# A change to a kernel

A Trainium2 kernel in Tile for eight cores. Each change is traced through the code before it is run; then its result is given, and at the end why.

## The inputs

From the reference program:

~~~python
kernel_name = 'mk_sandwich_d1_jaxref_r4_fad10a'
~~~

The reference program's inputs, by name, type and shape, before any split over the cores:

~~~text
L0_attn_x: bfloat16 [4, 1024, 256]
L0_attn_Wc_down: bfloat16 [256, 128]
L0_attn_Wq_up: bfloat16 [128, 256]
L0_attn_Wkv_up: bfloat16 [128, 32]
L0_attn_Wc_proj: bfloat16 [256, 256]
L0_ffn_centroids: bfloat16 [8, 256]
L0_ffn_ln_g: bfloat16 [8, 256]
L0_ffn_ln_b: bfloat16 [8, 256]
L0_ffn_W1: bfloat16 [8, 256, 1024]
L0_ffn_b1: bfloat16 [8, 1024]
L0_ffn_W2: bfloat16 [8, 1024, 256]
L0_ffn_b2: bfloat16 [8, 256]
~~~

## The kernel

This version passes the check below.

~~~python
import contextlib
import numpy as np
from concourse import mybir
import concourse.bass as bass
from concourse.libnrt import ArmIdentity
from concourse.kernels.custom_comms.operand import get_peer_info
dt = mybir.dt
AF = mybir.ActivationFunctionType
ALU = mybir.AluOpType
ET = mybir.EngineType
AX = mybir.AxisListType
F32, F16, BF = dt.float32, dt.float16, dt.bfloat16
EPS = 1e-5
GROUPS = [[0, 1], [2, 3]]
CAP = 64
NOV = 3
RANGE2 = 256.0
HIGH = 100000
def input_shard_spec():
    return {"L0_attn_x": (("core_a", "core_b"), None, None)}
def _tables():
    p = np.arange(128)
    ident = np.eye(128)
    upper = (p[:, None] < p[None, :]).astype(np.float64)
    ones = np.ones((128, 128))
    iota = np.tile(np.arange(896)[None], (128, 1))
    blocks = np.zeros((128, 512))
    for e in range(8):
        blocks[e, 64 * e:64 * e + 64] = 1
    cols = np.stack([p + 128 * s for s in range(5)] + [0 * p, 640 + (p % 64), 0 * p, 0 * p, 0 * p], 1)
    const_d = np.tile((512 - 64 - 64 * np.arange(8))[None], (128, 1))
    t16 = np.concatenate([ident, upper, ones, iota, blocks, cols, const_d, p[:, None]], 1).astype(np.float16)
    offs = {}
    o = 0
    for n, w in (("ident", 128), ("upper", 128), ("ones", 128), ("iota", 896), ("blocks", 512), ("cols", 10), ("const_d", 8), ("pcol", 1)):
        offs[n] = (o, w)
        o += w
    tok = np.array([2 * (i % 64) + i // 64 for i in range(128)])
    mask = np.stack([(tok[:, None] <= 2 * np.arange(64)[None] + a) for a in range(2)]).astype(np.float16) * np.float16(65504)
    tok2 = np.concatenate([tok, tok + 128])
    mask2 = np.stack([np.where(tok2[None] <= 2 * p[:, None] + a, 0.0, -1e30) for a in range(2)]).astype(np.float32)
    return t16, offs, mask, mask2
def kernel(tc, ins, outs):
    nc = tc.nc
    out = outs[0]
    x = ins["L0_attn_x"]
    t16, offs, mask_np, mask2_np = _tables()
    d_t16 = nc.inline_tensor(t16, name="k_t16")
    d_mask = nc.inline_tensor(mask_np, name="k_mask")
    d_mask2 = nc.inline_tensor(mask2_np, name="k_mask2")
    with contextlib.ExitStack() as es:
        cst = es.enter_context(tc.tile_pool(name="cst", bufs=1))
        wk = es.enter_context(tc.tile_pool(name="wk", bufs=2))
        pp = es.enter_context(tc.tile_pool(name="pp", bufs=13))
        ps_s = es.enter_context(tc.tile_pool(name="ps_s", bufs=2, space=bass.MemoryType.PSUM))
        ps_v = es.enter_context(tc.tile_pool(name="ps_v", bufs=1, space=bass.MemoryType.PSUM))
        ps_w = es.enter_context(tc.tile_pool(name="ps_w", bufs=2, space=bass.MemoryType.PSUM))
        pro_es = contextlib.ExitStack()
        pro = pro_es.enter_context(tc.tile_pool(name="pro", bufs=1))
        PV = ps_v.tile([128, 4, 256], F32, name="PV")
        def psum_s():
            return ps_s.tile([128, 2, 512], F32, name="s", tag="s")
        def psum_w(dtype=F32):
            return ps_w.tile([128, 512 if dtype == F32 else 1024], dtype, name="w", tag="w")
        xt = pro.tile([128, 4, 2, 256], BF, name="xt")
        def load_x(j, eng):
            eng.dma_start(out=xt[:, j], in_=x[0, 256 * j:256 * j + 256, :].rearrange("(p s) d -> p s d", s=2))
        T16 = cst.tile([128, t16.shape[1]], F16, name="T16")
        wc = cst.tile([128, 2, 128], BF, name="wc")
        wq = cst.tile([128, 256], BF, name="wq")
        wkv = cst.tile([128, 32], BF, name="wkv")
        load_x(0, nc.sync)
        load_x(1, nc.scalar)
        nc.scalar.dma_start(out=T16[:, 0:384], in_=d_t16[:, 0:384])
        nc.gpsimd.dma_start(out=wkv[:], in_=ins["L0_attn_Wkv_up"][:, :])
        nc.gpsimd.dma_start(out=wq[:], in_=ins["L0_attn_Wq_up"][:, :])
        nc.scalar.dma_start(out=wc[:], in_=ins["L0_attn_Wc_down"].rearrange("(k p) l -> p k l", p=128))
        nc.scalar.preload_act_table_set("natural_log_exp_and_others")
        load_x(2, nc.sync)
        load_x(3, nc.sync)
        pid = nc.partition_id([ET.PE, ET.SP])
        par = pid % 2
        mask = cst.tile([128, 64], F16, name="mask")
        xo = cst.tile([128, 4, 256], BF, name="xo")
        mask2 = pro.tile([128, 256], F32, name="mask2")
        wp = cst.tile([128, 2, 256], BF, name="wp")
        cen = cst.tile([8, 256], BF, name="cen")
        lng = cst.tile([128, 256], BF, name="lng")
        lnb = cst.tile([128, 256], BF, name="lnb")
        b2 = cst.tile([128, 256], BF, name="b2")
        b1 = cst.tile([128, 1024], BF, name="b1")
        W1 = cst.tile([128, 8, 2, 1024], BF, name="W1")
        W2 = cst.tile([128, 8, 8, 256], BF, name="W2")
        mhalf = cst.tile([128, 8], F32, name="mhalf")
        nc.gpsimd.memset(mhalf[:], -0.5)
        wqp = cst.tile([128, 16, 32], BF, name="wqp")
        wkp = cst.tile([128, 4, 32], BF, name="wkp")
        v_sb = cst.tile([128, 8, 32], F16, name="v_sb")
        def zero(t):
            nc.gpsimd.memset(t.bitcast(dt.uint32), 0)
        zero(wkp[:].rearrange("p r c -> p (r c)"))
        zero(wqp[:].rearrange("p r c -> p (r c)"))
        nc.gpsimd.tensor_copy(out=wkp[:, :, 0:16], in_=wkv[:, 0:16].unsqueeze(1).to_broadcast([128, 4, 16]))
        nc.gpsimd.tensor_copy(out=wqp[:, :, 0:16], in_=wq[:].rearrange("p (h d) -> p h d", h=16))
        zero(v_sb[:].rearrange("p r c -> p (r c)"))
        nc.gpsimd.memset(v_sb[:, :, 0:1], 1.0)
        for tile_ in (b2, lng, lnb, b1):
            zero(tile_[:])
        nc.sync.dma_start(out=mask[:], in_=d_mask[bass.ds(par, 1)].rearrange("o p c -> (o p) c"))
        nc.sync.dma_start(out=xo[:], in_=x[0].rearrange("(j p s) d -> s p j d", j=4, s=2)[bass.ds(par, 1)].rearrange("o p j d -> p (o j) d"))
        nc.sync.dma_start(out=wp[:], in_=ins["L0_attn_Wc_proj"].rearrange("(k p) n -> p k n", p=128))
        nc.sync.dma_start(out=cen[:], in_=ins["L0_ffn_centroids"][:, :])
        nc.sync.dma_start(out=T16[:, 384:], in_=d_t16[:, 384:])
        for dst, key in ((lng, "ln_g"), (lnb, "ln_b"), (b2, "b2"), (b1, "b1")):
            nc.sync.dma_start(out=dst[0:8], in_=ins["L0_ffn_" + key][:, :])
        for e in range(0, 8, 2):
            nc.sync.dma_start(out=W1[:, e:e + 2], in_=ins["L0_ffn_W1"][e:e + 2].rearrange("e (k p) f -> p e k f", p=128))
        for e in range(0, 8, 2):
            nc.sync.dma_start(out=W2[:, e:e + 2], in_=ins["L0_ffn_W2"][e:e + 2].rearrange("e (k p) d -> p e k d", p=128))
        nc.sync.dma_start(out=mask2[:], in_=d_mask2[bass.ds(par, 1)].rearrange("o p c -> (o p) c"))
        def tab(n, rows=128):
            o, w = offs[n]
            return T16[0:rows, o:o + w]
        ident, upper, ones = tab("ident"), tab("upper"), tab("ones")
        kbias = cst.tile([128, 1], F32, name="kbias")
        nc.vector.tensor_reduce(out=kbias[:], in_=ident.rearrange("p (r c) -> p r c", r=4)[:, :, 16:17].rearrange("p r c -> p (r c)"), axis=AX.X, op=ALU.add)
        sel32 = cst.tile([128, 1], F32, name="sel32")
        nc.vector.tensor_reduce(out=sel32[:], in_=ident.rearrange("p (r c) -> p r c", r=4)[:, :, 0:16], axis=AX.XY, op=ALU.add)
        sel = cst.tile([128, 1], BF, name="sel")
        nc.vector.tensor_copy(out=sel[:], in_=sel32[:])
        ident32 = cst.tile([128, 128], F32, name="ident32")
        nc.gpsimd.tensor_copy(out=ident32[:], in_=ident)
        identb = cst.tile([8, 8], BF, name="identb")
        nc.gpsimd.tensor_copy(out=identb[:], in_=T16[0:8, 0:8])
        xn = pro.tile([128, 4, 2, 256], F16, name="xn")
        xnT = pro.tile([128, 2, 4, 256], F16, name="xnT")
        latT = pro.tile([128, 4, 256], F16, name="latT")
        kT = cst.tile([128, 1024], F16, name="kT")
        qT = cst.tile([128, 4, 512], F16, name="qT")
        sqk = pro.tile([32, 1024], BF, name="sqk")
        sqq = pro.tile([128, 4, 512], BF, name="sqq")
        mv1 = cst.tile([128, 4, 2, 2], F32, name="mv1")
        rs1 = cst.tile([128, 4, 2], F32, name="rs1")
        latv = latT[:].rearrange("l j t -> l (j t)").rearrange("l (b c) -> l b c", c=128)
        def rsqrt(dst, src, on_act):
            if on_act:
                nc.scalar.activation(dst, src, AF.Ln)
                nc.scalar.activation(dst, dst, AF.Exp, scale=-0.5)
            else:
                n = src.shape[-1]
                nc.gpsimd.tensor_tensor(out=dst, in0=src, in1=mhalf[:, 0:n], op=ALU.pow)
        def copy(dst, src, on_act):
            if on_act:
                nc.scalar.copy(out=dst, in_=src)
            else:
                nc.vector.tensor_copy(out=dst, in_=src)
        def pro_stats(j, on_act):
            st = wk.tile([128, 2, 6], F32, name="st")
            for s in range(2):
                nc.vector.bn_stats(out=st[:, s], in_=xt[:, j, s])
            for s in range(2):
                nc.vector.bn_aggr(out=mv1[:, j, s], in_=st[:, s])
            nc.vector.tensor_scalar(rs1[:, j], mv1[:, j, :, 1], EPS, None, op0=ALU.add)
            rsqrt(rs1[:, j], rs1[:, j], on_act)
        def pro_norm(j):
            for s in range(2):
                nc.vector.tensor_scalar(xn[:, j, s], xt[:, j, s], mv1[:, j, s, 0:1], rs1[:, j, s:s + 1], op0=ALU.subtract, op1=ALU.mult)
        def pro_xT(j, act):
            pT = psum_w(F16)
            for k in range(2):
                for s in range(2):
                    nc.tensor.transpose(pT[:, (2 * k + s) * 128:(2 * k + s) * 128 + 128], xn[:, j, s, 128 * k:128 * k + 128], ident)
            for k in range(2):
                src = pT[:, 256 * k:256 * k + 256].rearrange("p (s h c) -> p h s c", s=2, h=2)
                dst = xnT[:, k, j].rearrange("p (h s c) -> p h s c", h=2, s=2)
                copy(dst, src, act and k == 0)
        def pro_lat(j, act):
            pl = psum_w()
            for k in range(2):
                nc.tensor.matmul(pl[:, 0:256], wc[:, k], xnT[:, k, j], start=(k == 0), stop=(k == 1))
            copy(latT[:, j], pl[:, 0:256], act)
        def pro_kv(j, act):
            pk = psum_w()
            nc.tensor.matmul(pk[:, 0:256], wkp[:].rearrange("p r c -> p (r c)"), latT[:, j], start=True, stop=True)
            for h in range(2):
                nc.tensor.matmul(pk[:, 256 + 16 * h:272 + 16 * h], latT[:, j, 128 * h:128 * h + 128], wkv[:, 16:32], start=True, stop=True)
            nc.vector.tensor_scalar(kT[:, 256 * j:256 * j + 256], pk[:, 0:256], kbias[:], None, op0=ALU.add)
            copy(v_sb[:, 2 * j:2 * j + 2, 1:17], pk[:, 256:288].rearrange("p (h c) -> p h c", h=2), act)
        def pro_q(jj, hg, act):
            pq = psum_w()
            for i in range(2):
                g = 2 * hg + i
                nc.tensor.matmul(pq[:, 256 * i:256 * i + 256], wqp[:, 4 * g:4 * g + 4].rearrange("p h c -> p (h c)"),
                                 latv[:, 4 * jj:4 * jj + 4, bass.ds(par * 64, 64)], start=True, stop=True)
            copy(qT[:, 2 * hg:2 * hg + 2, 256 * jj:256 * jj + 256], pq[:, 0:512].rearrange("p (g c) -> p g c", g=2), act)
        def squares_k():
            nc.vector.tensor_tensor(out=sqk[:], in0=kT[0:32], in1=kT[0:32], op=ALU.mult)
        def squares_q(jj):
            nc.vector.tensor_tensor(out=sqq[:, :, 256 * jj:256 * jj + 256], in0=qT[:, :, 256 * jj:256 * jj + 256], in1=qT[:, :, 256 * jj:256 * jj + 256], op=ALU.mult)
        def chunks(grp):
            q0, w = 128 * grp[0], 128 * len(grp)
            for kb in range(2 * grp[-1] + 2):
                c0 = max(q0, 64 * kb)
                n = q0 + w - c0
                gpc = 2 if n > 128 else 4
                for g0 in range(0, 4, gpc):
                    for rp in range(2):
                        yield kb, c0, n, gpc, g0, rp
        def score_exp(P, ch):
            kb, c0, n, gpc, g0, rp = ch
            sc = psum_s()
            for gi in range(gpc):
                for ri in range(2):
                    r = 2 * rp + ri
                    nc.tensor.matmul(sc[:, ri, gi * n:(gi + 1) * n], kT[32 * r:32 * r + 32, 128 * kb:128 * kb + 128],
                                     qT[32 * r:32 * r + 32, g0 + gi, c0:c0 + n], start=True, stop=True)
            nc.scalar.activation(P[:, :, 0:gpc * n], sc[:, :, 0:gpc * n], AF.Exp, scale=0.25)
        def newP():
            return pp.tile([128, 2, 512], F16, name="P", tag="P")
        def diag_mask(P, ch):
            kb, c0, n, gpc, g0, rp = ch
            if c0 == 64 * kb:
                pview = P[:, :, 0:gpc * n].rearrange("p r (g c) -> p r g c", g=gpc)
                nc.vector.tensor_tensor(out=pview[:, :, :, 0:64], in0=pview[:, :, :, 0:64],
                                        in1=mask[:].unsqueeze(1).unsqueeze(1).to_broadcast([128, 2, gpc, 64]), op=ALU.min)
        def add_values(pair, grp):
            q0 = 128 * grp[0]
            kb, c0, n, gpc, g0, _ = pair[0][1]
            for gi in range(gpc):
                g = g0 + gi
                for rp in range(2):
                    for ri in range(2):
                        r = 2 * rp + ri
                        nc.tensor.matmul(PV[32 * r:32 * r + 32, g, c0 - q0:c0 - q0 + n], v_sb[:, kb], pair[rp][0][:, ri, gi * n:(gi + 1) * n],
                                         start=(kb == 0 and g % 2 == 0), stop=(kb == 2 * grp[-1] + 1), skip_group_check=True)
        cT = cst.tile([128, 2, 8], BF, name="cT")
        gT = cst.tile([128, 2, 8], F32, name="gT")
        bT = cst.tile([128, 2, 8], F32, name="bT")
        def small_tables():
            pc = psum_w(BF)
            for k in range(2):
                for i, src in enumerate((cen, lng, lnb)):
                    nc.tensor.transpose(pc[:, 16 * i + 8 * k:16 * i + 8 * k + 8], src[0:8, 128 * k:128 * k + 128], identb[:])
            for i, dst in enumerate((cT, gT, bT)):
                nc.vector.tensor_copy(out=dst[:], in_=pc[:, 16 * i:16 * i + 16].rearrange("p (k e) -> p k e", k=2))
        def pairs(grp):
            chs = list(chunks(grp))
            return [(chs[i], chs[i + 1]) for i in range(0, len(chs), 2)]
        es.enter_context(tc.manual_schedule(engines={ET.PE}))
        for j in range(2):
            pro_stats(j, True)
        pro_norm(0)
        pro_norm(1)
        pro_xT(0, True)
        pro_xT(1, True)
        pro_lat(0, True)
        pro_lat(1, True)
        pro_kv(0, True)
        pro_q(0, 0, True)
        pro_kv(1, True)
        pro_q(0, 1, True)
        side = []
        for j in (2, 3):
            pro_stats(j, False)
            side.append(lambda j=j: (pro_norm(j), pro_xT(j, False)))
        for j in (2, 3):
            side.append(lambda j=j: pro_lat(j, False))
        for j in (2, 3):
            side.append(lambda j=j: pro_kv(j, False))
        side.append(lambda: (pro_q(1, 0, False), squares_k()))
        side.append(lambda: (pro_q(1, 1, False), squares_q(0), squares_q(1)))
        side.append(small_tables)
        pend = []
        for pair in pairs(GROUPS[0]):
            for ch in pair:
                P = newP()
                score_exp(P, ch)
                pend.append((P, ch))
                if side:
                    side.pop(0)()
        while side:
            side.pop(0)()
        pn = psum_w()
        for j in range(4):
            for g in range(4):
                nc.tensor.matmul(pn[:, j:j + 1], sqq[:, g, 128 * j:128 * j + 128], sel[:], start=(g == 0), stop=(g == 3))
        for kb in range(8):
            nc.tensor.matmul(pn[:, 4 + kb:5 + kb], sqk[:, 128 * kb:128 * kb + 128], sel[0:32], start=True, stop=True)
        nm = wk.tile([128, 2], F32, name="nm")
        nc.vector.tensor_reduce(out=nm[:, 0:1], in_=pn[:, 0:4], axis=AX.X, op=ALU.max)
        nc.vector.tensor_reduce(out=nm[:, 1:2], in_=pn[:, 4:12], axis=AX.X, op=ALU.max)
        pnt = psum_w()
        for i in range(2):
            nc.tensor.transpose(pnt[0:1, 128 * i:128 * i + 128], nm[:, i:i + 1], ident32[:])
        nmr = wk.tile([1, 2], F32, name="nmr")
        nc.vector.tensor_reduce(out=nmr[:], in_=pnt[0:1, 0:256].rearrange("p (a b) -> p a b", a=2), axis=AX.X, op=ALU.max)
        safe = cst.tile([1, 1], dt.int32, name="safe")
        nc.vector.tensor_scalar(safe[:], nmr[:, 0:1], nmr[:, 1:2], RANGE2, op0=ALU.mult, op1=ALU.is_le)
        ok = nc.values_load(safe[0:1, 0:1], engines=[ET.PE, ET.Activation, ET.DVE, ET.Pool, ET.SP], min_val=0, max_val=1)
        with tc.If(ok == 0):
            for j in range(4):
                mrow = wk.tile([128, 4, 128], F16, name="mrow", bufs=1)
                nc.vector.memset(mrow[:], 0.0)
                nk = 256 * (j + 1)
                for h in range(16):
                    g, r = h // 4, h % 4
                    sf = psum_s()[:].rearrange("p a b -> p (a b)")
                    for o in range(0, nk, 512):
                        n = min(512, nk - o)
                        nc.tensor.matmul(sf[:, o:o + n], qT[32 * r:32 * r + 32, g, 128 * j:128 * j + 128], kT[32 * r:32 * r + 32, o:o + n], start=True, stop=True)
                    nc.vector.tensor_tensor(out=sf[:, nk - 256:nk], in0=sf[:, nk - 256:nk], in1=mask2[:], op=ALU.add)
                    nc.vector.tensor_reduce(out=mrow[:, g, 32 * r + 16:32 * r + 17], in_=sf[:, 0:nk], axis=AX.X, op=ALU.max, negate=True)
                pm = psum_w(F16)
                for g in range(4):
                    nc.tensor.transpose(pm[:, 128 * g:128 * g + 128], mrow[:, g], ident)
                nc.vector.tensor_tensor(out=qT[:, :, 128 * j:128 * j + 128], in0=pm[:, 0:512].rearrange("p (g c) -> p g c", g=4),
                                        in1=qT[:, :, 128 * j:128 * j + 128], op=ALU.add)
            for P, ch in pend:
                score_exp(P, ch)
        pro_es.close()
        late = es.enter_context(tc.tile_pool(name="late", bufs=1))
        by_logical = {}
        for k in range(128):
            a = ArmIdentity(k, n=128)
            by_logical[a.logical] = a
        W1x = late.tile([128, NOV, 2, 1024], BF, name="W1x")
        W2x = late.tile([128, NOV, 8, 256], BF, name="W2x")
        c32 = cst.tile([128, 10], F32, name="c32")
        tail = [False]
        flip = [0]
        wn = [0]
        spare = []
        def evac(dst, src, relu=False):
            flip[0] ^= 1
            if tail[0] and flip[0]:
                if relu:
                    nc.scalar.activation(dst, src, AF.Relu)
                else:
                    nc.scalar.copy(out=dst, in_=src)
            elif relu:
                nc.vector.tensor_scalar(dst, src, 0.0, None, op0=ALU.max)
            else:
                nc.vector.tensor_copy(out=dst, in_=src)
        def work():
            wn[0] += 1
            if tail[0] and wn[0] % 3:
                if not spare:
                    sc = psum_s()
                    spare.extend([sc[:, 0], sc[:, 1]])
                return spare.pop(0)
            return psum_w()
        nsl = 512 + CAP * NOV
        ne = CAP * NOV
        V = [{}, {}]
        def front(gi_, grp):
            nt = len(grp)
            G = f"g{gi_}"
            t_sb = cst.tile([128, nt, 256], F32, name="t_" + G)
            xln = cst.tile([128, nt, 256], F16, name="xln_" + G)
            xn4 = cst.tile([128, nt, 256], F16, name="xn4_" + G)
            OH = cst.tile([128, nt, 8], F16, name="OH_" + G)
            cc = cst.tile([128, nt], F32, name="cc_" + G)
            idx = cst.tile([128, nt], F32, name="idx_" + G)
            yu = wk.tile([128, 4, 256], F16, name="yu", bufs=1)
            for hb in range(2):
                if tail[0] and hb == 0:
                    nc.scalar.mul(out=yu[:, 0:2], in_=PV[:, 0:2], mul=1.0 / 256)
                else:
                    nc.vector.tensor_scalar(yu[:, 2 * hb:2 * hb + 2], PV[:, 2 * hb:2 * hb + 2], 1.0 / 256, None, op0=ALU.mult)
            yield
            pu = psum_w(F16)
            for t in range(nt):
                for g in range(4):
                    nc.tensor.transpose(pu[:, 512 * t + 128 * g:512 * t + 128 * g + 128], yu[:, g, 128 * t:128 * t + 128], ident)
            puv = pu[:].rearrange("p (t h c) -> p t h c", t=nt, c=32)
            rden = wk.tile([128, nt, 16], F32, name="rden", bufs=1)
            nc.vector.reciprocal(rden[:], puv[:, :, :, 0])
            y = wk.tile([128, nt, 16, 16], F16, name="y", bufs=1)
            nc.vector.tensor_tensor(out=y[:], in0=puv[:, :, :, 1:17], in1=rden[:].unsqueeze(3).to_broadcast([128, nt, 16, 16]), op=ALU.mult)
            yield
            yield
            py = psum_w(F16)
            for t in range(nt):
                for k in range(2):
                    o = 128 * (2 * t + k)
                    nc.tensor.transpose(py[:, o:o + 128], y[:, t, 8 * k:8 * k + 8].rearrange("p h d -> p (h d)"), ident)
            yT = wk.tile([128, 2 * nt, 128], F16, name="yT", bufs=1)
            evac(yT[:], py[:, 0:256 * nt].rearrange("p (a c) -> p a c", c=128))
            yield
            pr = work()
            st2 = wk.tile([128, nt, 6], F32, name="st2")
            mv2 = wk.tile([128, nt, 2], F32, name="mv2")
            rs2 = wk.tile([128, nt], F32, name="rs2")
            for t in range(nt):
                for k in range(2):
                    nc.tensor.matmul(pr[:, 256 * t:256 * t + 256], yT[:, 2 * t + k], wp[:, k], start=(k == 0), stop=(k == 1))
            for t in range(nt):
                nc.vector.bn_stats(out=st2[:, t], in_=pr[:, 256 * t:256 * t + 256])
                nc.vector.bn_aggr(out=mv2[:, t], in_=st2[:, t])
            nc.vector.tensor_scalar(rs2[:], mv2[:, :, 1], EPS, None, op0=ALU.add)
            rsqrt(rs2[:], rs2[:], tail[0])
            yield
            yield
            st3 = wk.tile([128, nt, 6], F32, name="st3")
            mv3 = wk.tile([128, nt, 2], F32, name="mv3")
            ve3 = wk.tile([128, 2, nt], F32, name="ve3")
            rs3 = wk.tile([128, 2, nt], F32, name="rs3")
            for t, j in enumerate(grp):
                nc.vector.scalar_tensor_tensor(t_sb[:, t], pr[:, 256 * t:256 * t + 256], rs2[:, t:t + 1], xo[:, j], op0=ALU.mult, op1=ALU.add)
                nc.vector.bn_stats(out=st3[:, t], in_=t_sb[:, t])
                nc.vector.bn_aggr(out=mv3[:, t], in_=st3[:, t])
            nc.gpsimd.tensor_tensor(out=cc[:], in0=mv2[:, :, 0], in1=rs2[:], op=ALU.mult)
            nc.vector.tensor_scalar(ve3[:, 0], mv3[:, :, 1], EPS, None, op0=ALU.add)
            nc.vector.tensor_scalar(ve3[:, 1], mv3[:, :, 1], 1.0 + EPS, EPS * EPS, op0=ALU.mult, op1=ALU.add)
            rsqrt(rs3[:].rearrange("p a t -> p (a t)"), ve3[:].rearrange("p a t -> p (a t)"), tail[0])
            yield
            yield
            for t in range(nt):
                nc.vector.tensor_scalar(xln[:, t], t_sb[:, t], mv3[:, t, 0:1], rs3[:, 0, t:t + 1], op0=ALU.subtract, op1=ALU.mult)
            for t in range(nt):
                nc.gpsimd.tensor_scalar(xn4[:, t], t_sb[:, t], mv3[:, t, 0:1], rs3[:, 1, t:t + 1], op0=ALU.subtract, op1=ALU.mult)
            yield
            px = psum_w(F16)
            for t in range(nt):
                for k in range(2):
                    o = 128 * (2 * t + k)
                    nc.tensor.transpose(px[:, o:o + 128], xln[:, t, 128 * k:128 * k + 128], ident)
            xT = wk.tile([128, 4, 128], F16, name="xT", bufs=1)
            evac(xT[:], px[:, 0:512].rearrange("p (a c) -> p a c", a=4))
            yield
            plg = work()
            for t in range(nt):
                for k in range(2):
                    nc.tensor.matmul(plg[:, 8 * t:8 * t + 8], xT[:, 2 * t + k], cT[:, k], start=(k == 0), stop=(k == 1))
            lg = wk.tile([128, nt, 8], F32, name="lg")
            nc.vector.tensor_copy(out=lg[:], in_=plg[:, 0:8 * nt].rearrange("p (t e) -> p t e", e=8))
            ix = wk.tile([128, nt, 8], dt.uint32, name="ix")
            mx = wk.tile([128, nt, 8], F32, name="mx")
            for t in range(nt):
                nc.vector.max(out=mx[:, t], in_=lg[:, t])
            for t in range(nt):
                nc.vector.max_index(out=ix[:, t], in_max=mx[:, t], in_values=lg[:, t])
            nc.vector.tensor_copy(out=idx[:], in_=ix[:, :, 0])
            for t in range(nt):
                nc.vector.tensor_scalar(OH[:, t], tab("iota")[:, 0:8], idx[:, t:t + 1], None, op0=ALU.is_equal)
            yield
            yield
            prk = work()
            for t in range(nt):
                for t2 in range(t):
                    nc.tensor.matmul(prk[:, 8 * t:8 * t + 8], ones, OH[:, t2], start=(t2 == 0), stop=False)
                nc.tensor.matmul(prk[:, 8 * t:8 * t + 8], upper, OH[:, t], start=(t == 0), stop=True)
            for t in range(nt):
                nc.tensor.matmul(prk[:, 8 * nt:8 * nt + 8], ones, OH[:, t], start=(t == 0), stop=(t == nt - 1))
            slot = cst.tile([128, nt], F32, name="slot_" + G)
            rk = wk.tile([128, 2, nt], F32, name="rk")
            tmp = wk.tile([128, nt, 8], F32, name="tmp")
            nc.vector.tensor_tensor(out=tmp[:], in0=OH[:], in1=prk[:, 0:8 * nt].rearrange("p (t e) -> p t e", e=8), op=ALU.mult)
            nc.vector.tensor_reduce(out=rk[:, 0], in_=tmp[:], axis=AX.X, op=ALU.add)
            cnt = wk.tile([128, 8], F32, name="cnt")
            nc.vector.tensor_copy(out=cnt[:], in_=prk[:, 8 * nt:8 * nt + 8])
            novf = wk.tile([128, 8], F32, name="novf")
            nc.vector.tensor_scalar(novf[:], cnt[:], float(CAP), None, op0=ALU.is_gt)
            for k in range(2, NOV + 1):
                nc.vector.scalar_tensor_tensor(novf[:], cnt[:], float(CAP * k), novf[:], op0=ALU.is_gt, op1=ALU.add)
            incl = wk.tile([128, 8], F32, name="incl")
            nc.vector.tensor_tensor_scan(incl[:], ones[:, 0:8], novf[:], 0.0, op0=ALU.mult, op1=ALU.add)
            exi = cst.tile([1, 8], dt.int32, name="exi_" + G)
            exc = wk.tile([128, NOV, 8], F32, name="exc")
            exf = cst.tile([128, NOV], F32, name="exf_" + G)
            nc.vector.tensor_tensor(out=exc[:], in0=incl[:].unsqueeze(1).to_broadcast([128, NOV, 8]),
                                    in1=tab("iota")[:, 0:NOV].unsqueeze(2).to_broadcast([128, NOV, 8]), op=ALU.is_le)
            nc.vector.tensor_reduce(out=exf[:], in_=exc[:], axis=AX.X, op=ALU.add)
            nc.vector.tensor_scalar(exf[:], exf[:], 7.0, None, op0=ALU.min)
            nc.vector.tensor_copy(out=exi[:, 0:NOV], in_=exf[0:1])
            for k in range(NOV):
                ex = nc.sync.value_load(exi[0:1, k:k + 1], min_val=0, max_val=7)
                nc.sync.dma_start(out=W1x[:, k], in_=ins["L0_ffn_W1"][bass.ds(ex, 1)].rearrange("o (k p) f -> p (o k) f", p=128))
                nc.sync.dma_start(out=W2x[:, k], in_=ins["L0_ffn_W2"][bass.ds(ex, 1)].rearrange("o (k p) d -> p (o k) d", p=128))
            V[gi_].update(locals())
            dd = wk.tile([128, 8], F32, name="dd")
            nc.vector.tensor_tensor(out=dd[:], in0=incl[:], in1=novf[:], op=ALU.subtract)
            nc.vector.scalar_tensor_tensor(dd[:], dd[:], float(CAP), tab("const_d"), op0=ALU.mult, op1=ALU.add)
            tmp2 = wk.tile([128, nt, 8], F32, name="tmp2")
            nc.vector.tensor_tensor(out=tmp2[:], in0=OH[:], in1=dd[:].unsqueeze(1).to_broadcast([128, nt, 8]), op=ALU.mult)
            nc.vector.tensor_reduce(out=rk[:, 1], in_=tmp2[:], axis=AX.X, op=ALU.add)
            nc.vector.scalar_tensor_tensor(slot[:], rk[:, 0], float(CAP), rk[:, 1], op0=ALU.is_ge, op1=ALU.mult)
            nc.vector.tensor_tensor(out=slot[:], in0=slot[:], in1=rk[:, 0], op=ALU.add)
            nc.vector.scalar_tensor_tensor(slot[:], idx[:], float(CAP), slot[:], op0=ALU.mult, op1=ALU.add)
            V[gi_].update(locals())
            yield
        def dispatch(gi_, grp):
            nt = len(grp)
            v = V[gi_]
            slot, exf, xn4 = v["slot"], v["exf"], v["xn4"]
            Pm = late.tile([128, nt, nsl], F16, name="Pm")
            for t in range(nt):
                nc.vector.tensor_scalar(Pm[:, t], tab("iota")[:, 0:nsl], slot[:, t:t + 1], None, op0=ALU.is_equal)
            oho = late.tile([128, NOV, CAP], F16, name="oho")
            nc.vector.tensor_tensor(out=oho[:], in0=exf[:].unsqueeze(2).to_broadcast([128, NOV, CAP]),
                                    in1=tab("pcol").unsqueeze(1).to_broadcast([128, NOV, CAP]), op=ALU.is_equal)
            ohf = oho[:].rearrange("p k c -> p (k c)")
            yield
            yield
            xs = late.tile([128, 2, nsl], F16, name="xs")
            for k in range(2):
                pd = work()
                for t in range(nt):
                    nc.tensor.matmul(pd[:, 0:512], xn4[:, t, 128 * k:128 * k + 128], Pm[:, t, 0:512], start=(t == 0), stop=(t == nt - 1))
                for e in range(8):
                    if tail[0] and k == 0:
                        nc.scalar.activation(xs[:, k, 64 * e:64 * e + 64], pd[:, 64 * e:64 * e + 64], AF.Identity, bias=bT[:, k, e:e + 1], scale=gT[:, k, e:e + 1])
                    else:
                        nc.vector.tensor_scalar(xs[:, k, 64 * e:64 * e + 64], pd[:, 64 * e:64 * e + 64], gT[:, k, e:e + 1], bT[:, k, e:e + 1], op0=ALU.mult, op1=ALU.add)
                yield
            ne = CAP * NOV
            pg = work()
            for k in range(2):
                nc.tensor.matmul(pg[:, ne * k:ne * k + ne], lng[:, 128 * k:128 * k + 128], ohf, start=True, stop=True)
            gx = wk.tile([128, 2 * ne], F32, name="gx", bufs=1)
            evac(gx[:], pg[:, 0:2 * ne])
            pd = work()
            for k in range(2):
                for t in range(nt):
                    nc.tensor.matmul(pd[:, ne * k:ne * k + ne], xn4[:, t, 128 * k:128 * k + 128], Pm[:, t, 512:nsl], start=(t == 0), stop=(t == nt - 1))
            xe = wk.tile([128, 2 * ne], F32, name="xe", bufs=1)
            nc.vector.tensor_tensor(out=xe[:], in0=pd[:, 0:2 * ne], in1=gx[:], op=ALU.mult)
            pb = work()
            for k in range(2):
                nc.tensor.matmul(pb[:, ne * k:ne * k + ne], lnb[:, 128 * k:128 * k + 128], ohf, start=True, stop=True)
            nc.vector.tensor_tensor(out=xs[:, :, 512:nsl], in0=pb[:, 0:2 * ne].rearrange("p (k c) -> p k c", k=2), in1=xe[:].rearrange("p (k c) -> p k c", k=2), op=ALU.add)
            yield
            V[gi_].update(locals())
        def begin(gi_):
            V[gi_]["hT"] = late.tile([128, 8, nsl], F16, name="hT")
            V[gi_]["ysb"] = late.tile([128, 6, 256], F16, name="ysb")
        def fixed(gi_, grp):
            v = V[gi_]
            xs, hT, ysb = v["xs"], v["hT"], v["ysb"]
            for f in range(8):
                ph = work()
                nc.tensor.matmul(ph[:, 0:512], b1[:, 128 * f:128 * f + 128], tab("blocks"), start=True, stop=False, skip_group_check=True)
                for e in range(8):
                    for k in range(2):
                        nc.tensor.matmul(ph[:, 64 * e:64 * e + 64], W1[:, e, k, 128 * f:128 * f + 128], xs[:, k, 64 * e:64 * e + 64],
                                         start=False, stop=(k == 1), skip_group_check=True)
                    if e == 3:
                        yield
                evac(hT[:, f, 0:512], ph[:, 0:512], relu=True)
                yield
            for ep in range(4):
                py2 = work()
                nc.tensor.matmul(py2[:, 0:256], tab("blocks")[:, 128 * ep:128 * ep + 128], b2[:], start=True, stop=False, skip_group_check=True)
                for f in range(8):
                    for i in range(2):
                        e = 2 * ep + i
                        nc.tensor.matmul(py2[64 * i:64 * i + 64, 0:256], hT[:, f, 64 * e:64 * e + 64], W2[:, e, f], start=False, stop=(f == 7), skip_group_check=True)
                    if f == 3:
                        yield
                evac(ysb[:, ep], py2[:, 0:256])
                yield
        def extra(gi_, grp):
            v = V[gi_]
            xs, hT, ysb, ohf = v["xs"], v["hT"], v["ysb"], v["ohf"]
            for f0 in range(0, 8, 2):
                ph = work()
                for f in range(f0, f0 + 2):
                    o = ne * (f - f0)
                    nc.tensor.matmul(ph[:, o:o + ne], b1[:, 128 * f:128 * f + 128], ohf, start=(f == f0), stop=False, skip_group_check=True)
                    for b in range(NOV):
                        for k in range(2):
                            nc.tensor.matmul(ph[:, o + 64 * b:o + 64 * b + 64], W1x[:, b, k, 128 * f:128 * f + 128], xs[:, k, 512 + 64 * b:576 + 64 * b],
                                             start=False, stop=(k == 1), skip_group_check=True)
                evac(hT[:, f0:f0 + 2, 512:nsl], ph[:, 0:2 * ne].rearrange("p (f c) -> p f c", f=2), relu=True)
                yield
            for b0 in range(0, NOV, 2):
                nb = min(2, NOV - b0)
                py2 = work()
                nc.tensor.matmul(py2[0:64 * nb, 0:256], ohf[:, 64 * b0:64 * (b0 + nb)], b2[:], start=True, stop=False, skip_group_check=True)
                for f in range(8):
                    for i in range(nb):
                        o = 512 + 64 * (b0 + i)
                        nc.tensor.matmul(py2[64 * i:64 * i + 64, 0:256], hT[:, f, o:o + 64], W2x[:, b0 + i, f], start=False, stop=(f == 7), skip_group_check=True)
                evac(ysb[0:64 * nb, 4 + b0 // 2], py2[0:64 * nb, 0:256])
            yield
        def unsort(gi_, grp):
            nt = len(grp)
            v = V[gi_]
            slot = v["slot"]
            psl = work()
            for t in range(nt):
                dg = wk.tile([128, 128], F16, name="dg")
                nc.vector.tensor_scalar(dg[:], ident, slot[:, t:t + 1], None, op0=ALU.mult)
                nc.tensor.matmul(psl[:, 128 * t:128 * t + 128], ones, dg[:], start=True, stop=True)
            srow = late.tile([128, 128 * nt], F16, name="srow")
            evac(srow[:], psl[:, 0:128 * nt])
            PT = late.tile([128, 6, 128 * nt], F16, name="PT")
            for s in range(4):
                nc.vector.tensor_scalar(PT[:, s], srow[:], c32[:, s:s + 1], None, op0=ALU.is_equal)
            nc.vector.tensor_scalar(PT[:, 4], srow[:], c32[:, 4:5], None, op0=ALU.is_equal)
            nc.vector.tensor_scalar(PT[0:64, 5], srow[0:64], c32[0:64, 6:7], None, op0=ALU.is_equal)
            yield
            V[gi_].update(locals())
        def finish(gi_, grp):
            nt = len(grp)
            G = f"g{gi_}"
            v = V[gi_]
            PT, ysb, xln, cc, t_sb = v["PT"], v["ysb"], v["xln"], v["cc"], v["t_sb"]
            og = cst.tile([128, nt, 256], BF, name="og_" + G)
            pm = work()
            mv4 = wk.tile([128, nt, 2], F32, name="mv4")
            rs4 = wk.tile([128, nt], F32, name="rs4")
            c4 = wk.tile([128, nt], F32, name="c4")
            for t in range(nt):
                dst = pm[:, 256 * t:256 * t + 256]
                nc.tensor.matmul(dst, ident, xln[:, t], start=True, stop=False)
                for s in range(5):
                    nc.tensor.matmul(dst, PT[:, s, 128 * t:128 * t + 128], ysb[:, s], start=False, stop=False)
                nc.tensor.matmul(dst, PT[0:64, 5, 128 * t:128 * t + 128], ysb[0:64, 5], start=False, stop=True)
            st4 = wk.tile([128, nt, 6], F32, name="st4")
            for t in range(nt):
                nc.vector.bn_stats(out=st4[:, t], in_=pm[:, 256 * t:256 * t + 256])
                nc.vector.bn_aggr(out=mv4[:, t], in_=st4[:, t])
            nc.vector.tensor_scalar(rs4[:], mv4[:, :, 1], EPS, None, op0=ALU.add)
            rsqrt(rs4[:], rs4[:], tail[0])
            yield
            yield
            nc.vector.tensor_tensor(out=c4[:], in0=mv4[:, :, 0], in1=rs4[:], op=ALU.mult)
            nc.vector.tensor_tensor(out=c4[:], in0=c4[:], in1=cc[:], op=ALU.add)
            w4 = wk.tile([128, nt, 256], F32, name="w4", bufs=1)
            for t in range(nt):
                nc.vector.tensor_scalar(w4[:, t], pm[:, 256 * t:256 * t + 256], rs4[:, t:t + 1], c4[:, t:t + 1], op0=ALU.mult, op1=ALU.subtract)
                nc.vector.tensor_tensor(out=og[:, t], in0=w4[:, t], in1=t_sb[:, t], op=ALU.add)
            yield
            every = evs[gi_]
            with tc.collective(replica_groups=[list(range(8))], shared_outs=[every[:]], sems=1, alternate_barrier_sems=True) as col:
                (recv,) = col.sems
                for arm in tc.SwitchCoreId([ET.Pool], n=128):
                    r = arm.logical % 8
                    root = by_logical[arm.logical - r]
                    if r != 0:
                        pi = get_peer_info(arm.pa, root.pa)
                        col.remote_dma(every[:, r].rearrange("p t d -> p (t d)"), og[:].rearrange("p t d -> p (t d)"), remote_sem=recv, pid=pi.peer_pid, routing_id=pi.peer_routing_id, dma_engine_mask=pi.peer_dma_mask)
                    else:
                        col.wait_entry_barrier(synchronizes=[every[:]])
                        tot = sum(bin(get_peer_info(by_logical[arm.logical + k].pa, root.pa).peer_dma_mask).count("1") for k in range(1, 8))
                        col.wait_inc(recv, tot, acquire=[every[:]])
            ov = out.rearrange("b (j p s) d -> p b s j d", j=4, s=2)
            oeng = nc.scalar if gi_ else nc.sync
            for t, j in enumerate(grp):
                oeng.dma_start(out=ov[:, 0, 0, j], in_=og[:, t])
            for r in range(1, 8):
                (oeng if r % 2 else nc.sync).dma_start(out=ov[:, r // 2, r % 2, grp[0]:grp[-1] + 1], in_=every[:, r])
        evs = []
        for i, grp in enumerate(GROUPS):
            if i == 0:
                every = late.tile([128, 8, len(grp), 256], BF, name="every")
                zero(every[:].rearrange("p r t d -> p (r t d)"))
            evs.append(every)
        nc.vector.tensor_copy(out=c32[:], in_=tab("cols"))
        for P, ch in pend:
            diag_mask(P, ch)
        doneA = [(pend[i], pend[i + 1]) for i in range(0, len(pend), 2)]
        doneB = []
        def chain(*gens):
            for g in gens:
                yield from g()
        A, B = GROUPS
        gA = chain(lambda: front(0, A), lambda: dispatch(0, A))
        startedA = False
        for pair in pairs(B):
            cur = []
            for ch in pair:
                P = newP()
                score_exp(P, ch)
                diag_mask(P, ch)
                cur.append((P, ch))
                if doneA:
                    add_values(doneA.pop(0), A)
                    if not doneA:
                        next(gA)
                        startedA = True
                else:
                    next(gA, None)
                    if len(cur) == 1 and doneB:
                        add_values(doneB.pop(0), B)
            doneB.append(tuple(cur))
        while doneB:
            add_values(doneB.pop(0), B)
        for _ in gA:
            pass
        tail[0] = True
        begin(0)
        gA = chain(lambda: extra(0, A), lambda: fixed(0, A), lambda: unsort(0, A))
        i = 0
        for _ in front(1, B):
            i += 1
            for _ in range(2 if i > 2 else 1):
                next(gA, None)
        for _ in gA:
            pass
        fA = finish(0, A)
        next(fA)
        begin(1)
        for _ in dispatch(1, B):
            pass
        for _ in chain(lambda: fixed(1, B), lambda: unsort(1, B), lambda: extra(1, B)):
            next(fA, None)
        for _ in fA:
            pass
        for _ in finish(1, B):
            pass
~~~

## The check

Each version is built for the chip and then run in the instruction-level simulator with its race detector on. The run must end, and the outputs must be finite and agree with the reference within bounds. A version can fail by a data race, a semaphore race, a deadlock, NaN or inf, wrong values, a read of memory that it has not written, or a refusal by the build. The simulator fills memory that was never written with NaN and refuses most reads of bytes that still belong to an earlier tile. Tile gives a tile its slot at its first write; tiles of one tag take their slots in the order in which the code first writes them, while other ready work may be reordered; a deadlock over slots is found when the kernel is built.

## Change 1, to the kernel above

~~~diff
--- before.py
+++ after.py
@@ -246,7 +246,8 @@
         def pairs(grp):
             chs = list(chunks(grp))
             return [(chs[i], chs[i + 1]) for i in range(0, len(chs), 2)]
-        es.enter_context(tc.manual_schedule(engines={ET.PE}))
+        ordered = contextlib.ExitStack()
+        ordered.enter_context(tc.manual_schedule(engines={ET.PE}))
         for j in range(2):
             pro_stats(j, True)
         pro_norm(0)
@@ -690,23 +691,19 @@
         for _ in gA:
             pass
         tail[0] = True
+        ordered.close()
+        def run(*gens):
+            for g in gens:
+                for _ in g:
+                    pass
         begin(0)
-        gA = chain(lambda: extra(0, A), lambda: fixed(0, A), lambda: unsort(0, A))
-        i = 0
-        for _ in front(1, B):
-            i += 1
-            for _ in range(2 if i > 2 else 1):
-                next(gA, None)
-        for _ in gA:
-            pass
-        fA = finish(0, A)
-        next(fA)
+        with tc.high_priority(offset=HIGH):
+            run(front(1, B))
+        run(extra(0, A), fixed(0, A))
         begin(1)
-        for _ in dispatch(1, B):
-            pass
-        for _ in chain(lambda: fixed(1, B), lambda: unsort(1, B), lambda: extra(1, B)):
-            next(fA, None)
-        for _ in fA:
-            pass
-        for _ in finish(1, B):
-            pass
+        with tc.high_priority(offset=HIGH // 2):
+            run(dispatch(1, B))
+        run(unsort(0, A))
+        with tc.high_priority(offset=HIGH // 4):
+            run(fixed(1, B), extra(1, B), unsort(1, B), finish(1, B))
+        run(finish(0, A))
~~~

### Trace

1. The diff, hunk by hunk.
   - Hunk 1: `es.enter_context(tc.manual_schedule(engines={ET.PE}))` becomes a private stack `ordered`. It concerns the PE order only.
   - Hunk 2a: `ordered.close()` follows `tail[0] = True`, so PE order in the tail is left to the scheduler. A helper `run` drains generators.
   - Hunk 2b: `front(1, B)` now runs whole at high priority, before `extra(0, A), fixed(0, A)`. It touches `W1x`, `W2x`, PSUM tags `s` and `w`, and wk tags.
   - Hunk 2c: `begin(1)` makes the second `hT` and `ysb` tiles. `dispatch(1, B)` then rewrites tags `Pm`, `oho`, `xs`, and `unsort(0, A)` writes `srow`, `PT`.
   - Hunk 2d: `fixed(1, B), extra(1, B), unsort(1, B), finish(1, B)` run next, and `run(finish(0, A))` comes last. These touch `ysb`, `hT`, `PT`, PSUM tags and `every`.

2. Hunk 1 and `ordered.close()`. Is PE work in the tail still ordered by its data? Tile tracks RAW, WAR and WAW from accesses, so the explicit PE order is not the only ordering. Accumulation groups sharing a bank are the place to look: `ph` in `extra` has `start=(f == f0)` on one matmul for two column groups of 192, and in `fixed` the `blocks` matmul covers all 512 columns with start. The later matmuls of `fixed` overlap the bytes of the opening one, so they stay behind it. In `extra`, the f0+1 opener with start=False writes columns 192:384, disjoint from f0's columns. The Trainium skill's PSUM page says a `first_mm` clears the whole bank's bits, so a reordering there would matter. Whether the scheduler would reorder two TensorE writes to one tile is not shown, so this stays open and carries little weight.

3. Generators and names. `run(front(1, B))`, `run(extra(0, A), fixed(0, A))` and the four-argument call create generator objects, but their bodies start only when iterated. So `v["ohf"]`, `v["xs"]`, `v["PT"]` are looked up when due: `dispatch(1)` fills `V[1]` before `fixed(1)`, `unsort(1)` fills `PT` before `finish(1)`, and `begin(1)` fills `hT`, `ysb`. `V[gi_].update(locals())` in `front` and `dispatch` carries neither `hT` nor `ysb`. No name is missing.

4. Is `W1x` still right for group A? It is one tile, made once by `late.tile([128, NOV, 2, 1024], ...)`. `front` writes it: `nc.sync.dma_start(out=W1x[:, k], in_=ins["L0_ffn_W1"][bass.ds(ex, 1)]...)` for k = 0, 1, 2. `front(0)` loads A's overflow experts.
   - Before the change, `gA` began with `extra(0, A)`. Front step 1 advances it once, step 2 once, then two per step. `extra` has five yields, so it had issued all its reads of `W1x` well before front's tenth-yield section with the loads.
   - Now the whole of `front(1, B)` is coded before `extra(0, A)`. The dependency tracker makes `extra(0)` read after B's writes.
   
   Group A's overflow slots would thus be multiplied by B's experts `exf_g1`, while `xs` and `ohf` use A's. When A and B have different overflow experts this gives finite wrong values.

5. Pool rotation in `late`, which has `bufs=1`. `xs`: A's readers `extra(0)`, `fixed(0)` are coded before `dispatch(1)`, so the slot frees. `hT`: the readers of A's tile are also in `extra(0)` and `fixed(0)`; the next writer is `fixed(1)`. `Pm`, `oho`: A's `oho` is read through `ohf` in `extra(0)`, coded earlier. Those close.

6. `ysb` is different. Its default tag has one slot. A's tile is written in `extra(0)` and `fixed(0)` and read by `finish(0)`: `nc.tensor.matmul(dst, PT[:, s, ...], ysb[:, s], ...)`. B's tile takes its slot at its first write, `evac(ysb[:, ep], py2[:, 0:256])` in `fixed(1)`. The release of A's tile depends on all its accessors, and those in `finish(0)` are now coded after everything of B. Could the scheduler hoist `finish(0)` ahead, since it has its data? That needs its PSUM tile `pm = work()`, whose tag order must be counted.

7. Counting `work()`. Before the tail, `front(0)` calls it 3 times (`pr`, `plg`, `prk`) and `dispatch(0)` 5 times (two `pd`, `pg`, `pd`, `pb`), so `wn` = 8. In the tail a call with `wn % 3` nonzero takes half of an `s` tile.
   - `front(1)`: 9, 10, 11.
   - `extra(0)`: 12 to 17. `fixed(0)`: 18 to 29 (8 `ph`, 4 `py2`).
   - `dispatch(1)`: 30 to 34. `unsort(0)`: 35.
   - `fixed(1)`: `ph` 36 to 43, `py2` 44 to 47.
   - `extra(1)`: `ph` 48 to 51, `py2` 52, 53. `unsort(1)`: 54.
   - `finish(1)`: 55. `finish(0)`: 56.
   
   Multiples of 3 go to `w`. The rest pair up from (10, 11) onward: (43, 44), (46, 47), (49, 50), (52, 53), (55, 56).

8. The `s` tag with `bufs=2`, first, middle and last.
   - (10, 11) and the tiles up to (40, 41) hold nothing that waits on `ysb` of B, so they rotate.
   - (43, 44): half 44 is `py2` for ep = 0, freed only when its evac into B's `ysb` has run.
   - (46, 47): ep = 2 and ep = 3, freed only by evacs into the same `ysb`.
   - (49, 50), then (52, 53), then (55, 56) must be first written after those, in code order.
   
   With both slots held by (43, 44) and (46, 47), tile (55, 56) gets none. `finish(0)`'s `pm` is half 56, so its matmuls cannot be placed. They are the reads that would release A's `ysb`.

9. Can priority or engine choice break the ring? `high_priority` changes the choice among ready work. It gives no slot and does not alter the first-write order of a tag. Hoisting tile (55, 56) before (46, 47) is what would be needed, and the tag order forbids it. The ring is: B's `ysb` slot waits on `finish(0)`'s matmuls, these on `s` tile (55, 56), that on (43, 44) being freed, and that on the evac into B's `ysb`.

10. `PT` repeats the pattern: `unsort(1)` writes B's `PT` into the one slot, while A's `PT` is read in `finish(0)`. Another new order, `every` used by `finish(1)` and then `finish(0)`, is one tile with tracked accesses and adds no slot cycle.

11. Weighing. The stale expert weights of step 4 would show only in a run. The slot cycle of step 8 holds on every schedule, independent of data, and is found when the kernel is built, so it should be met first. The forecast is a deadlock over `ysb` and the `s` tag.

Verdict before the run: it deadlocks (chance of passing: 2 in 100).

### Result

The version deadlocked.

~~~text
concourse.bass_interp.DeadlockException: Deadlock detected!
Tile ysb_2002 (needed by I-2228, InstTensorCopy from kernel.py::344) is waiting for a slot of tag 'ysb' (without tag= or offset=, a tile's tag is its name) of pool 'late' (bufs=1); all of that tag's slots are held by ysb_1531.
Tile s_2301 (needed by I-2302, InstMatmult from kernel.py::570) is waiting for a slot of tag 's' (without tag= or offset=, a tile's tag is its name) of pool 'ps_s' (bufs=2); all of that tag's slots are held by s_2192, s_2248.
Tile PT_2386 (needed by I-2387, InstTensorScalarPtr from kernel.py::600) is waiting for a slot of tag 'PT' (without tag= or offset=, a tile's tag is its name) of pool 'late' (bufs=1); all of that tag's slots are held by PT_2054.
If the tiles on a line above must be live at the same time, raise bufs= for their tag or give some of them another tag.
Core 0, ins I-2267, InstMatmult from kernel.py::554 deadlocked waiting for instruction I-2266, InstTensorCopy from kernel.py::344 to complete in instruction I-2267
Core 0, ins I-2268, InstMatmult from kernel.py::558 deadlocked waiting for instruction I-2266, InstTensorCopy from kernel.py::344 to complete in instruction I-2268
Core 0, ins I-2268, InstMatmult from kernel.py::558 deadlocked waiting for instruction I-2267, InstMatmult from kernel.py::554 to start in instruction I-2268
Core 0, ins I-2269, InstMatmult from kernel.py::558 deadlocked waiting for instruction I-2266, InstTensorCopy from kernel.py::344 to complete in instruction I-2269
Core 0, ins I-2269, InstMatmult from kernel.py::558 deadlocked waiting for instruction I-2268, InstMatmult from kernel.py::558 to start in instruction I-2269
Core 0, ins I-2269, InstMatmult from kernel.py::558 deadlocked waiting for instruction I-2267, InstMatmult from kernel.py::554 to start in instruction I-2269
Core 0, ins I-2270, InstMatmult from kernel.py::558 deadlocked waiting for instruction I-2268, InstMatmult from kernel.py::558 to start in instruction I-2270
[cut]
~~~

## Trying a fix

Steps 6 to 10 hold: `ysb_2002` waits on `ysb_1531`, `s_2301` on `s_2192` and `s_2248`, `PT_2386` on `PT_2054`. `finish(0, A)` must precede `fixed(1, B)`. Step 4's hidden `W1x`/`W2x` overwrite also needs `extra(0, A)` before `front(1, B)`.

~~~diff
--- before.py
+++ after.py
@@ -698,12 +698,12 @@
                     pass
         begin(0)
+        run(extra(0, A))
         with tc.high_priority(offset=HIGH):
             run(front(1, B))
-        run(extra(0, A), fixed(0, A))
+        run(fixed(0, A))
         begin(1)
         with tc.high_priority(offset=HIGH // 2):
             run(dispatch(1, B))
-        run(unsort(0, A))
+        run(unsort(0, A), finish(0, A))
         with tc.high_priority(offset=HIGH // 4):
             run(fixed(1, B), extra(1, B), unsort(1, B), finish(1, B))
-        run(finish(0, A))
~~~

A's reads of `ysb`, `PT` and the overflow weights now precede B's writes. The `work()` calls become 9 to 14 for `extra(0, A)`, 15 to 17 for `front(1, B)` and 36 for `finish(0, A)`, a `w` tile, so no ring is seen. No tile is added, and `every` serves A first again. The remaining risk is the freed PE order around shared banks; the message's start waits between matmuls suggest that queue order is kept. Chance of passing: 82 in 100.

The patched version passed the check.

The pass bears out the patched order; the patched version was not run on a chip. It cures the slot ring and the overwrite in the code, but no run tested the `extra(0, A)` hunk alone. "`finish(0, A)` must precede" is too strong: a second slot for the blocked tags would also open the ring, if it fitted. The same holds for "also needs `extra(0, A)` before `front(1, B)`": only `extra(0, A)`'s reads of `W1x` and `W2x` must be coded before `front(1, B)`'s loads, as in the kernel before the change, where the two were interleaved. Given up is only the late coding of `finish(0, A)` and `extra(0, A)`; the priorities and scheduler-chosen PE order stay.

## Why change 1 failed

The deciding rule is in the statement of the check: tiles of one tag are first written in code order, and a deadlock over slots is found when the kernel is built. Before the change `next(fA)` issued `finish(0)`'s matmuls before `begin(1)`, which kept `ysb` and `PT` safe. For `W1x` and `W2x`, single tiles, a reader coded after a write gets that write's data; there the interleaving kept `extra(0)`'s reads ahead of `front(1)`'s loads.

On a chip. The build stops while the instructions are being ordered, so no program exists and nothing reaches a chip.

The trace in hindsight. The forecast was right; steps 6 to 10 decided it. The `wn` count of 8, then 9 to 56, recounts correctly. Step 4 is false in "front's tenth-yield section with the loads": `front` has twelve yields before the `W1x` loads. Its conclusion stands, since `extra(0)` has issued all its reads after five advances, against 22 by then. The build of the failing version stopped before any run, so no printed run shows wrong values from the overwrite. Step 2's doubt about PE reordering rested on unshown scheduler behaviour; the patched version passed with `ordered.close()` in place, which shows no harm in this check and proves no general rule.

To carry over. When a change moves the last reader of a one-slot tile behind the next tile of the same tag, list every slot, in any pool, that stays held while the next tile's first write is blocked. Then check whether the reader itself needs something that waits for one of these slots, for example through a tag's first-write order, through data or through an engine order fixed by `manual_schedule`. Here both were PSUM tiles of tag `s`. Then check single tiles that are rewritten in place: a reader moved behind the rewrite causes no slot deadlock by itself and reads the new data.
